# A change to a kernel

A Trainium2 kernel in Tile. Each change is traced through the code before it is run; then its result is given, and at the end why.

## The inputs

The reference program's inputs, by name, type and shape:

~~~text
L0_attn_hidden_states: float32 [16, 512, 256]
L0_attn_W_in: float32 [256, 1024]
L0_attn_conv_w: float32 [4, 512]
L0_attn_conv_b: float32 [512]
L0_attn_W_x: float32 [512, 48]
L0_attn_W_dt: float32 [16, 512]
L0_attn_b_dt: float32 [512]
L0_attn_A_log: float32 [512, 16]
L0_attn_D: float32 [512]
L0_attn_W_out: float32 [512, 256]
L0_ffn_w_gate: float32 [704, 256]
L0_ffn_w_up: float32 [704, 256]
L0_ffn_w_down: float32 [256, 704]
L1_attn_Wq: float32 [256, 256]
L1_attn_bq: float32 [256]
L1_attn_Wk: float32 [256, 256]
L1_attn_bk: float32 [256]
L1_attn_Wv: float32 [256, 256]
L1_attn_bv: float32 [256]
L1_attn_Wo: float32 [256, 256]
L1_attn_bo: float32 [256]
L1_ffn_base_w: float32 [256, 256]
L1_ffn_base_b: float32 [256]
L1_ffn_lora_A: float32 [256, 8]
L1_ffn_lora_B: float32 [8, 8, 256]
L1_ffn_router_w: float32 [8, 256]
L1_ffn_router_b: float32 [8]
~~~

## The kernel

This version passes the check below. Parts that the changes do not touch are left out, as marked.

~~~python
from contextlib import ExitStack
import concourse.bass as bass
import concourse.tile as tile
from concourse import mybir
from concourse._compat import with_exitstack
from concourse.masks import make_identity
F32 = mybir.dt.float32
BF16 = mybir.dt.bfloat16
AF = mybir.ActivationFunctionType
ALU = mybir.AluOpType
AX = mybir.AxisListType
PSUM = bass.MemoryType.PSUM
P = 128
NB, SEQ, D = 16, 512, 256
NC4 = SEQ // P
KD = D // P
DFF = 704
KF = 6
BLK = 16
DI = 512
NDC = DI // P
NS = 16
DTR = 16
DCONV = 4
NH, HD = 16, 16
NE, NR = 8, 8
NX = NE * NR + 1
EPS = 1e-5
MASKED = -1e30
# ... lines 30 to 61 left out
):
    nc = tc.nc
    const = ctx.enter_context(tc.tile_pool(name="const", bufs=1))
    lnp = ctx.enter_context(tc.tile_pool(name="ln", bufs=2))
    ident = const.tile([P, P], F32, name="ident")
    make_identity(nc, ident)
    ones = const.tile([1, P], F32, name="ones")
    nc.gpsimd.memset(ones, 1.0)
    eps = const.tile([P, 1], F32, name="eps")
    nc.gpsimd.memset(eps, EPS)
    xs = []
    for b in range(NB):
        xb = const.tile([P, NC4, D], F32, name=f"x{b}", tag=f"x{b}")
        xs.append(xb)
    def load_x(b):
        nc.sync.dma_start(out=xs[b], in_=hidden[b].rearrange("(c p) d -> p c d", p=P))
    def store_x(b):
        nc.sync.dma_start(out=out[b].rearrange("(c p) d -> p c d", p=P), in_=xs[b])
    def layernorm(b):
        x = xs[b]
        st = lnp.tile([P, NC4, 6], F32, name="st", tag="st")
        mv = lnp.tile([P, NC4, 2], F32, name="mv", tag="mv")
        for c in range(NC4):
            nc.vector.bn_stats(out=st[:, c, :], in_=x[:, c, :])
            nc.vector.bn_aggr(out=mv[:, c, :], in_=st[:, c, :])
        sd = lnp.tile([P, NC4], F32, name="sd", tag="sd")
        nc.scalar.activation(sd, mv[:, :, 1], AF.Sqrt, bias=eps)
        rs = lnp.tile([P, NC4], F32, name="rs", tag="rs")
        nc.vector.reciprocal(rs, sd)
        xh = lnp.tile([P, NC4, D], F32, name="xh", tag="xh")
        for c in range(NC4):
            nc.vector.tensor_scalar(
                xh[:, c, :], x[:, c, :], mv[:, c, 0:1], rs[:, c : c + 1],
                op0=ALU.subtract, op1=ALU.mult,
            )
        return xh
    def transpose_seq(xh, dst, psum_pool, tag):
        for k in range(KD):
            pt = psum_pool.tile([P, SEQ], F32, name="pt", tag=tag)
            for c in range(NC4):
                nc.tensor.transpose(
                    pt[:, c * P : (c + 1) * P], xh[:, c, k * P : (k + 1) * P], ident
                )
            nc.scalar.copy(dst[:, k, :], pt)
    BIG = float(2 ** 22)
    def quantise(pool, src, dst, n):
# ... lines 108 to 110 left out
        ns = pool.tile([P, nb], F32, name="ns", tag="q_ns")
        nc.vector.tensor_reduce(
            ns, s3, axis=AX.X, op=ALU.max, apply_absolute_value=True
        )
        nc.vector.tensor_scalar(ns, ns, -1.0 / 6.0, -1e-12, op0=ALU.mult, op1=ALU.min)
        ri = pool.tile([P, nb], F32, name="ri", tag="q_ri")
        nc.vector.reciprocal(ri, ns)
        nc.vector.tensor_scalar(ri, ri, 2.0 ** -24 - 1.0, None, op0=ALU.mult)
        v = pool.tile([P, n], F32, name="v", tag="q_v")
        v3 = v.rearrange("p (n k) -> p n k", k=BLK)
        nc.vector.tensor_tensor(
            v3, s3, ri.unsqueeze(2).to_broadcast([P, nb, BLK]), op=ALU.mult
        )
        c = pool.tile([P, n], F32, name="c", tag="q_c")
        nc.scalar.activation(c, v, AF.Abs, scale=BIG)
        yield
        nc.vector.scalar_tensor_tensor(v, c, 1.5 * BIG, v, op0=ALU.max, op1=ALU.add)
        nc.vector.scalar_tensor_tensor(v, c, 1.5 * BIG, v, op0=ALU.max, op1=ALU.subtract)
        nc.vector.tensor_tensor(
            d3, v3, ns.unsqueeze(2).to_broadcast([P, nb, BLK]), op=ALU.mult
        )
    def ffn_weights(wpool):
        wgT = wpool.tile([P, KD, DFF], F32, name="wgT")
        wuT = wpool.tile([P, KD, DFF], F32, name="wuT")
        wdT = wpool.tile([P, KF, D], F32, name="wdT")
        with tc.tile_pool(name="wq", bufs=1) as wq, tc.tile_pool(
            name="wq_ps", bufs=2, space=PSUM
        ) as wps:
            nfull = DFF // P
            rest = DFF - nfull * P
            for src, dst in ((w_gate, wgT), (w_up, wuT)):
                raw = wq.tile([P, KF, D], F32, name="raw", tag="raw", bufs=2)
                nc.vector.memset(raw[:, nfull, :], 0.0)
                nc.sync.dma_start(
                    out=raw[:, :nfull, :],
                    in_=src[: nfull * P, :].rearrange("(c p) k -> p c k", p=P),
                )
                nc.sync.dma_start(out=raw[:rest, nfull, :], in_=src[nfull * P :, :])
                q = wq.tile([P, KF, D], F32, name="q", tag="q", bufs=2)
                for _ in quantise(
                    wq, raw.rearrange("p c k -> p (c k)"),
                    q.rearrange("p c k -> p (c k)"), KF * D,
                ):
                    pass
                for k in range(KD):
                    for c0, c1 in ((0, 4), (4, KF)):
                        pt = wps.tile([P, 4, P], F32, name="pt", tag="pt")
                        for c in range(c0, c1):
                            nc.tensor.transpose(
                                pt[:, c - c0, :], q[:, c, k * P : (k + 1) * P], ident
                            )
                        w = min(c1 * P, DFF) - c0 * P
                        nc.scalar.copy(
                            dst[:, k, c0 * P : c0 * P + w],
                            pt.rearrange("p c f -> p (c f)")[:, :w],
                        )
            raw = wq.tile([P, KD, DFF], F32, name="rawd", tag="raw", bufs=2)
            nc.sync.dma_start(out=raw, in_=w_down.rearrange("(c p) k -> p c k", p=P))
            q = wq.tile([P, KD, DFF], F32, name="qd", tag="q", bufs=2)
            for _ in quantise(
                wq, raw.rearrange("p c k -> p (c k)"),
                q.rearrange("p c k -> p (c k)"), KD * DFF,
            ):
                pass
            for f in range(KF):
                fw = min(P, DFF - f * P)
                pt = wps.tile([P, 4, P], F32, name="pt", tag="pt")
                for c in range(KD):
                    nc.tensor.transpose(
                        pt[:fw, c, :], q[:, c, f * P : f * P + fw], ident
                    )
                nc.scalar.copy(
                    wdT[:fw, f, :].rearrange("p (c m) -> p c m", c=KD), pt[:fw, :KD, :]
                )
        return wgT, wuT, wdT
    def ffn_phase(weights, first):
        wgT, wuT, wdT = weights
        HF = DFF // 2
        with tc.tile_pool(name="f", bufs=2) as fp, tc.tile_pool(
            name="f_ps", bufs=2, space=PSUM
        ) as ps:
            xTs, hs, hqs = {}, {}, {}
            def make_x(b):
                xh = layernorm(b)
                xq = fp.tile([P, NC4, D], F32, name="xq", tag="xq")
                yield from quantise(
                    fp, xh.rearrange("p c d -> p (c d)"),
                    xq.rearrange("p c d -> p (c d)"), NC4 * D,
                )
                yield
                xT = fp.tile([P, KD, SEQ], F32, name="xT", tag="xT")
                transpose_seq(xq, xT, ps, "tr")
                xTs[b] = xT
            def make_h(b, pair, j):
                xT, h = xTs[b], hs[b, pair]
                c = pair * 2 + j
                for half in range(2):
                    cols = slice(half * HF, (half + 1) * HF)
                    g = ps.tile([P, HF], F32, name="g", tag="g")
                    u = ps.tile([P, HF], F32, name="u", tag="u")
# ... lines 211 to 216 left out
                    sl = fp.tile([P, HF], F32, name="sl", tag="sl", bufs=3)
                    nc.scalar.activation(sl, g, AF.Silu)
                    nc.vector.tensor_tensor(h[:, j, cols], sl, u, op=ALU.mult)
            def quantise_h(b, pair):
                h = hs.pop((b, pair))
                hq = fp.tile([P, 2, DFF], F32, name="hq", tag="hq")
                hqs[b, pair] = hq
                yield from quantise(
                    fp, h.rearrange("p c f -> p (c f)"),
                    hq.rearrange("p c f -> p (c f)"), 2 * DFF,
                )
            def make_o(b, pair, j):
                hq = hqs[b, pair]
                c = pair * 2 + j
                hT = fp.tile([P, KF, P], F32, name="hT", tag="hT")
                for f0, f1 in ((0, 4), (4, KF)):
                    pt = ps.tile([P, 4, P], F32, name="pt", tag="tr")
# ... lines 234 to 243 left out
                o = ps.tile([P, D], F32, name="o", tag="o")
# ... lines 245 to 259 left out
            units = [(b, pair) for b in range(NB) for pair in range(2)]
            ahead = iter(())
            for n in range(len(units) + 2):
                H = units[n] if n < len(units) else None
                Q = units[n - 1] if 0 <= n - 1 < len(units) else None
                O = units[n - 2] if n >= 2 else None
                if H and H[1] == 0:
                    if first and H[0] + 3 < NB:
                        load_x(H[0] + 3)
                    ahead = make_x(H[0] + 1) if H[0] + 1 < NB else iter(())
                quant = quantise_h(*Q) if Q else iter(())
                if H:
                    hs[H] = fp.tile([P, 2, DFF], F32, name="h", tag="h")
                    make_h(*H, 0)
                next(quant, None)
                if O:
                    make_o(*O, 0)
                next(ahead, None)
                if H:
                    make_h(*H, 1)
                next(quant, None)
                if O:
                    make_o(*O, 1)
                    del hqs[O]
                next(ahead, None)
    def mamba_phase():
        with tc.tile_pool(name="mw", bufs=1) as mw, tc.tile_pool(
            name="m1", bufs=1
        ) as m1, tc.tile_pool(name="m2", bufs=2) as m2, tc.tile_pool(
            name="m_y", bufs=1, space=PSUM
        ) as ps_y, tc.tile_pool(name="m_c", bufs=1, space=PSUM) as ps_c, tc.tile_pool(
            name="m_da", bufs=2, space=PSUM
        ) as ps_da, tc.tile_pool(name="m_ps", bufs=1, space=PSUM) as ps, tc.tile_pool(
            name="m_d", bufs=2, space=bass.MemoryType.DRAM
        ) as md:
            w_in = mw.tile([P, KD, 2 * DI], F32, name="w_in")
            nc.sync.dma_start(out=w_in, in_=W_in.rearrange("(k p) f -> p k f", p=P))
            PW = 80
            w_x = mw.tile([P, NDC, PW], F32, name="w_x")
            nc.vector.memset(w_x, 0.0)
            wx_src = W_x.rearrange("(c p) f -> p c f", p=P)
            for i in range(3):
                nc.sync.dma_start(
                    out=w_x[:, :, 32 * i : 32 * i + 16],
                    in_=wx_src[:, :, 16 * i : 16 * (i + 1)],
                )
            w_dt = mw.tile([DTR, DI], F32, name="w_dt")
            nc.sync.dma_start(out=w_dt, in_=W_dt)
            w_out = mw.tile([P, NDC, D], F32, name="w_out")
            nc.sync.dma_start(out=w_out, in_=W_out.rearrange("(c p) f -> p c f", p=P))
            cw = mw.tile([P, NDC, DCONV], F32, name="cw")
            nc.sync.dma_start(out=cw, in_=conv_wT.rearrange("(c p) k -> p c k", p=P))
            a_neg = mw.tile([P, NDC, NS], F32, name="a_neg")
            nc.sync.dma_start(out=a_neg, in_=A_log.rearrange("(c p) n -> p c n", p=P))
            nc.scalar.activation(a_neg, a_neg, AF.Exp)
            nc.vector.tensor_scalar(a_neg, a_neg, -1.0, None, op0=ALU.mult)
            vecs = {}
            for name, src in (("cb", conv_b), ("bdt", b_dt), ("dsk", D_skip)):
                t = mw.tile([P, NDC], F32, name=name)
                nc.sync.dma_start(out=t, in_=src.rearrange("(c p) -> p c", p=P))
                vecs[name] = t
            dskd = mw.tile([P, NDC, P], F32, name="dskd")
            for c in range(NDC):
                nc.vector.tensor_scalar(
                    dskd[:, c, :], ident, vecs["dsk"][:, c : c + 1], None, op0=ALU.mult
                )
            state, xTs, brows = {}, {}, {}
            def in_proj(xT, f):
                p = ps.tile([P, SEQ], F32, name="p", tag="mm")
                for k in range(KD):
                    nc.tensor.matmul(
                        p, lhsT=w_in[:, k, f * P : (f + 1) * P], rhs=xT[:, k, :],
                        start=(k == 0), stop=(k == KD - 1),
                    )
                return p
            def fetch_b(b, n):
                t = m2.tile([P, SEQ], F32, name="bt", tag="bt", bufs=3)
                nc.sync.dma_start(
                    out=t, in_=state[b][4][n : n + 1, :].to_broadcast([P, SEQ])
                )
                brows[b, n] = t
            def prepare(b):
                xh = layernorm(b)
                yield
                xT = m1.tile([P, KD, SEQ], F32, name="xT", tag="xT", bufs=2)
                transpose_seq(xh, xT, ps, "mm")
                xTs[b] = xT
                yield
                u = m1.tile([P, NDC, SEQ], F32, name="u", tag="u")
                for c in range(NDC):
                    xp = m1.tile([P, SEQ + DCONV - 1], F32, name="xp", tag="xp", bufs=2)
                    nc.gpsimd.memset(xp[:, : DCONV - 1], 0.0)
                    p = in_proj(xT, c)
                    nc.scalar.copy(xp[:, DCONV - 1 :], p)
                    nc.vector.tensor_scalar(
                        u[:, c, :], xp[:, :SEQ], cw[:, c, 0:1], None, op0=ALU.mult
                    )
                    for k in range(1, DCONV):
                        nc.vector.scalar_tensor_tensor(
                            u[:, c, :], xp[:, k : k + SEQ], cw[:, c, k : k + 1], u[:, c, :],
                            op0=ALU.mult, op1=ALU.add,
                        )
                    yield
                for c in range(NDC):
                    nc.scalar.activation(
                        u[:, c, :], u[:, c, :], AF.Silu, bias=vecs["cb"][:, c : c + 1]
                    )
                if b:
                    gate(b - 1)
                yield
                pp = ps.tile([PW, SEQ], F32, name="pp", tag="mm")
                for c in range(NDC):
                    nc.tensor.matmul(
                        pp, lhsT=w_x[:, c, :], rhs=u[:, c, :],
                        start=(c == 0), stop=(c == NDC - 1),
                    )
                proj = m2.tile([PW, SEQ], F32, name="proj", tag="proj")
                nc.scalar.copy(proj, pp)
                bd = md.tile([NS, SEQ], F32, name="bd", tag="bd")
                nc.sync.dma_start(out=bd, in_=proj[32 : 32 + NS, :])
                yield
                dt = m2.tile([P, NDC, SEQ], F32, name="dt", tag="dt")
                dtu = m2.tile([P, NDC, SEQ], F32, name="dtu", tag="dtu")
                for c in range(NDC):
                    p = ps.tile([P, SEQ], F32, name="p", tag="mm")
                    nc.tensor.matmul(
                        p, lhsT=w_dt[:, c * P : (c + 1) * P], rhs=proj[:DTR, :],
                        start=True, stop=True,
                    )
                    bdt = vecs["bdt"][:, c : c + 1]
                    nc.scalar.activation(dt[:, c, :], p, AF.Relu, bias=bdt)
                    e = dtu[:, c, :]
                    nc.scalar.activation(e, p, AF.Abs, bias=bdt)
                    nc.scalar.activation(e, e, AF.Exp, scale=-1.0)
                    if c == 1:
                        yield
                yield
                for c in range(NDC):
                    e = dtu[:, c, :]
                    lg = m1.tile([P, SEQ], F32, name="lg", tag="lg", bufs=2)
                    nc.scalar.activation(lg, e, AF.Ln, bias=1.0)
                    w1 = m1.tile([P, SEQ], F32, name="w1", tag="w1", bufs=2)
                    nc.vector.tensor_scalar(
                        w1, e, 1.0, 1.0, op0=ALU.add, op1=ALU.subtract
                    )
                    nc.vector.scalar_tensor_tensor(
                        lg, w1, 0.0, lg, op0=ALU.is_gt, op1=ALU.mult
                    )
                    nc.gpsimd.tensor_tensor(w1, e, w1, op=ALU.subtract)
                    nc.gpsimd.tensor_tensor(lg, lg, w1, op=ALU.add)
                    nc.gpsimd.tensor_tensor(dt[:, c, :], dt[:, c, :], lg, op=ALU.add)
                    nc.gpsimd.tensor_tensor(e, dt[:, c, :], u[:, c, :], op=ALU.mult)
                    if c == 1:
                        yield
                state[b] = (u, proj, dt, dtu, bd)
            zss = {}
            def gate(b):
                xT = xTs.pop(b)
                zs = m1.tile([P, NDC, SEQ], F32, name="zs", tag="zs")
                for c in range(NDC):
                    p = in_proj(xT, NDC + c)
                    nc.scalar.activation(zs[:, c, :], p, AF.Silu)
                zss[b] = zs
            def finish(b, y):
                zs = zss.pop(b)
                del state[b]
                for half in range(2):
                    cs = slice(2 * half, 2 * half + 2)
                    nc.vector.tensor_tensor(
                        zs[:, cs, :], zs[:, cs, :], y[:, cs, :], op=ALU.mult
                    )
                for t in range(0, NC4, 2):
                    o = ps.tile([P, 2, D], F32, name="o", tag="mm")
                    for j in range(2):
                        for c in range(NDC):
                            nc.tensor.matmul(
                                o[:, j, :], lhsT=zs[:, c, (t + j) * P : (t + j + 1) * P],
                                rhs=w_out[:, c, :], start=(c == 0), stop=(c == NDC - 1),
                            )
                    xc = xs[b][:, t : t + 2, :]
                    nc.vector.tensor_tensor(xc, xc, o, op=ALU.add)
            def c_row(b, n):
                proj = state[b][1]
                p = ps_c.tile([P, SEQ], F32, name="cp", tag="cp")
                nc.tensor.matmul(
                    p, lhsT=ident[64 : 64 + NS, 64 + n : 65 + n].to_broadcast([NS, P]),
                    rhs=proj[64 : 64 + NS, :], start=True, stop=True,
                )
                return p
            for _ in prepare(0):
                pass
            for n in range(2):
                fetch_b(0, n)
            for b in range(NB):
                ahead = prepare(b + 1) if b + 1 < NB else iter(())
                u, _, dt, dtu, _ = state[b]
                y = ps_y.tile([P, NDC, SEQ], F32, name="y", tag="y")
                for c in range(NDC):
                    nc.tensor.matmul(
                        y[:, c, :], lhsT=dskd[:, c, :], rhs=u[:, c, :], start=True, stop=False
                    )
                late = None
                def weigh(h, half, n, cp):
                    nc.vector.tensor_tensor(
                        h, h, cp.unsqueeze(1).to_broadcast([P, 2, SEQ]), op=ALU.mult
                    )
                    for j in range(2):
                        nc.tensor.matmul(
                            y[:, 2 * half + j, :], lhsT=ident, rhs=h[:, j, :],
                            start=False, stop=(n == NS - 1),
                        )
                for n in range(NS):
                    if n + 2 < NS:
                        fetch_b(b, n + 2)
                    bs = brows.pop((b, n))
                    cp = None
                    for half in range(2):
                        cs = slice(2 * half, 2 * half + 2)
                        bx = m2.tile([P, 2, SEQ], F32, name="bx", tag="bx")
                        nc.gpsimd.tensor_tensor(
                            bx, dtu[:, cs, :],
                            bs.unsqueeze(1).to_broadcast([P, 2, SEQ]), op=ALU.mult,
                        )
                        h = m2.tile([P, 2, SEQ], F32, name="h", tag="h", bufs=3)
                        for j in range(2):
                            c = 2 * half + j
                            da = ps_da.tile([P, SEQ], F32, name="da", tag="da")
                            nc.scalar.activation(
                                da, dt[:, c, :], AF.Exp, scale=a_neg[:, c, n : n + 1]
                            )
                            nc.vector.tensor_tensor_scan(
                                h[:, j, :], da, bx[:, j, :], 0.0, op0=ALU.mult, op1=ALU.add
                            )
                        if late:
                            weigh(*late)
                        if half == 0:
                            cp = c_row(b, n)
                        late = (h, half, n, cp)
                    next(ahead, None)
                weigh(*late)
                for _ in ahead:
                    pass
                if b + 1 < NB:
                    for n in range(2):
                        fetch_b(b + 1, n)
                else:
                    gate(b)
                finish(b, y)
    def lora_weights(wpool):
        wb = wpool.tile([P, KD, D], F32, name="lw_base")
        nc.sync.dma_start(out=wb, in_=base_wT.rearrange("(k p) f -> p k f", p=P))
        wr = wpool.tile([P, KD, NE + NR], F32, name="lw_small")
        nc.sync.dma_start(
            out=wr[:, :, :NE], in_=router_wT.rearrange("(k p) f -> p k f", p=P)
        )
        nc.sync.dma_start(
            out=wr[:, :, NE:], in_=lora_A.rearrange("(k p) f -> p k f", p=P)
        )
        lb = wpool.tile([NX, D], F32, name="lw_B")
        nc.sync.dma_start(out=lb[: NE * NR, :], in_=lora_B.rearrange("e r d -> (e r) d"))
        nc.vector.tensor_scalar(
            lb[: NE * NR, :], lb[: NE * NR, :], 2.0, None, op0=ALU.mult
        )
        nc.sync.dma_start(out=lb[NE * NR :, :], in_=base_b.unsqueeze(0))
        br = wpool.tile([1, NE + NR], F32, name="lw_br")
        nc.vector.memset(br, 0.0)
        nc.sync.dma_start(out=br[:, :NE], in_=router_b.unsqueeze(0))
        return wb, wr, lb, br
    def lora_phase(weights, last):
        wb, wr, lb, br = weights
        with tc.tile_pool(name="l", bufs=2) as lp, tc.tile_pool(
            name="l_ps", bufs=2, space=PSUM
        ) as ps:
            def part_g(b):
                xh = layernorm(b)
                xT = lp.tile([P, KD, SEQ], F32, name="xT", tag="xT")
                transpose_seq(xh, xT, ps, "tr")
                sm = ps.tile([P, NC4, NE + NR], F32, name="sm", tag="sm")
                for c in range(NC4):
                    for k in range(KD):
                        nc.tensor.matmul(
                            sm[:, c, :], lhsT=xT[:, k, c * P : (c + 1) * P],
                            rhs=wr[:, k, :], start=(k == 0), stop=False,
                        )
                    nc.tensor.matmul(sm[:, c, :], lhsT=ones, rhs=br, start=False, stop=True)
                s = lp.tile([P, NC4, NE + NR], F32, name="s", tag="s")
                nc.vector.tensor_copy(s, sm)
                lg, mid = s[:, :, :NE], s[:, :, NE:]
                mx = lp.tile([P, NC4], F32, name="mx", tag="mx")
                nc.vector.tensor_reduce(mx, lg, axis=AX.X, op=ALU.max)
                ex = lp.tile([P, NC4, NE], F32, name="ex", tag="ex")
# ... lines 551 to 556 left out
                gt = lp.tile([P, NC4, NE], BF16, name="gt", tag="gt")
# ... lines 558 to 560 left out
                cb = lp.tile([P, NC4, NX], F32, name="cb", tag="cb")
# ... lines 562 to 569 left out
            def part_o(b, xT, cb):
                pt = ps.tile([NX, SEQ], F32, name="pt", tag="ct")
# ... lines 572 to 575 left out
                cT = lp.tile([NX, SEQ], F32, name="cT", tag="cT")
                nc.scalar.copy(cT, pt)
                for c in range(NC4):
                    o = ps.tile([P, D], F32, name="o", tag="o")
# ... lines 580 to 597 left out
    def attn_phase():
        RS, RM = HD, HD + 1
        NJ = NH // 4
        HV = HD + 1
        VW = NH * HV + 16
        EOFF = (0, 512, 896, 1152)
        EW = 1280
        with tc.tile_pool(name="aw", bufs=1) as aw, tc.tile_pool(
            name="a", bufs=2
        ) as ap, tc.tile_pool(name="a_s", bufs=3, space=PSUM) as ps_s, tc.tile_pool(
            name="a_ps", bufs=2, space=PSUM
        ) as ps:
            wqk = []
            for name, w in (("q", Wq), ("k", Wk)):
                t = aw.tile([P, KD, NH, 32], F32, name=f"w{name}")
# ... lines 613 to 620 left out
            for name, w in (("v", Wv), ("o", Wo)):
                t = aw.tile([P, KD, D], F32, name=f"w{name}")
                nc.sync.dma_start(out=t, in_=w.rearrange("(k p) f -> p k f", p=P))
                wvo.append(t)
            bvb = aw.tile([P, D], F32, name="bvb")
            nc.sync.dma_start(out=bvb, in_=bv.unsqueeze(0).to_broadcast([P, D]))
            bob = aw.tile([P, D], F32, name="bob")
            nc.sync.dma_start(out=bob, in_=bo.unsqueeze(0).to_broadcast([P, D]))
            bq_t = aw.tile([P, NJ], F32, name="bq_t")
            nc.vector.memset(bq_t, 0.0)
            bk_t = aw.tile([P, NJ], F32, name="bk_t")
# ... lines 632 to 637 left out
            prow = aw.tile([P, 1], F32, name="prow")
# ... lines 639 to 645 left out
            is_s = aw.tile([P, 1], F32, name="is_s")
            nc.vector.tensor_scalar(is_s, prow, float(RS), None, op0=ALU.is_equal)
            neg_m = aw.tile([P, 1], F32, name="neg_m")
# ... lines 649 to 652 left out
            slope = aw.tile([P, NJ], F32, name="slope")
# ... lines 654 to 660 left out
            pos = aw.tile([P, SEQ], F32, name="pos")
# ... lines 662 to 665 left out
            kadd = aw.tile([P, NJ, SEQ], F32, name="kadd")
# ... lines 667 to 671 left out
            id16 = aw.tile([P, P], BF16, name="id16")
            nc.vector.tensor_copy(id16, ident)
            mask = aw.tile([P, P], BF16, name="mask")
# ... lines 675 to 679 left out
            mask_k = aw.tile([P, P], BF16, name="mask_k")
# ... lines 681 to 686 left out
            for r in range(3):
                if r < 2:
                    mx = aw.tile([P, NC4, 4, 32], F32, name=f"mx{r}")
                    nc.gpsimd.memset(mx, 0.0)
                    mxs.append(mx)
                va = aw.tile([P, NC4, VW], F32, name=f"va{r}")
# ... lines 693 to 695 left out
            def project(b):
# ... lines 697 to 700 left out
                xT = ap.tile([P, KD, SEQ], F32, name="xT", tag="xT")
                transpose_seq(xh, xT, ps, "mm")
                yield
                for half in range(2):
                    p = ps.tile([P, 2, D], F32, name="p", tag="mm")
# ... lines 706 to 722 left out
                for j in range(NJ):
                    cols = slice(j * P, (j + 1) * P)
                    p = ps.tile([P, SEQ], F32, name="p", tag="mm")
# ... lines 726 to 730 left out
                    q = ap.tile([P, SEQ], F32, name="q", tag="q", bufs=6)
# ... lines 732 to 736 left out
                    p = ps.tile([P, SEQ], F32, name="p", tag="mm")
# ... lines 738 to 742 left out
                    kk = ap.tile([P, SEQ], F32, name="kk", tag="kk", bufs=6)
# ... lines 744 to 746 left out
            def peak_step(b, j, part, pair):
                q, k = qs[b, j], ks[b, j]
                mx = mxs[(b * NJ + j) % 2]
                s = ps_s.tile([P, 2, SEQ], F32, name="s", tag="s")
# ... lines 751 to 772 left out
            def peak_rows(b, j):
                mx = mxs[(b * NJ + j) % 2]
                p = ps.tile([P, SEQ], F32, name="p", tag="mm")
                for t in range(NC4):
                    nc.tensor.transpose(
                        p[:, t * P : (t + 1) * P],
                        mx[:, t, :, :].rearrange("p i e -> p (i e)"), ident,
                    )
                q = qs[b, j]
                nc.vector.tensor_tensor(q, q, p, op=ALU.add)
            def weigh_step(b, j, part, pair, eT):
                q, k = qs[b, j], ks[b, j]
                s = ps_s.tile([P, 2, SEQ], F32, name="s", tag="s")
# ... lines 786 to 809 left out
            def apply_part(b, j, eT, o, chunks):
                va = vas[b % 3]
                for c in chunks:
                    for i in range(4):
                        h = 4 * j + i
                        nc.tensor.matmul(
                            o[32 * i : 32 * i + 32, c * P :],
                            lhsT=va[:, c, h * HV : h * HV + 32],
                            rhs=eT[:, i, EOFF[c] : EOFF[c] + SEQ - c * P],
                            start=(c == 0), stop=(c == NC4 - 1),
                        )
            def divide(j, o, os):
                oT = ap.tile([P, SEQ], F32, name="oT", tag="oT")
                nc.scalar.copy(oT, o)
                yield
                p = ps.tile([P, NC4, 4, 32], F32, name="p", tag="mm")
# ... lines 826 to 830 left out
                ri = ap.tile([P, NC4, 4], F32, name="ri", tag="ri")
# ... lines 832 to 838 left out
            def close(b, os):
                oT = ap.tile([P, KD, SEQ], F32, name="oTk", tag="oTk", bufs=1)
                for k in range(KD):
                    p = ps.tile([P, SEQ], F32, name="p", tag="mm")
# ... lines 843 to 848 left out
                for half in range(2):
                    r = ps.tile([P, 2, D], F32, name="r", tag="mm")
# ... lines 851 to 865 left out
            def aside(n):
                for _ in range(n):
                    while side:
                        if next(side[0], side) is side:
                            side.pop(0)
                            continue
                        break
                    else:
                        next(ahead, None)
            for u in range(len(units) + 2):
                A = units[u] if u < len(units) else None
                C = units[u - 1] if 0 <= u - 1 < len(units) else None
                Dn = units[u - 2] if u >= 2 else None
                if A and A[1] == 0:
                    for _ in ahead:
                        pass
                    ahead = project(A[0] + 1) if A[0] + 1 < NB else iter(())
                steps = [(part, pair) for part in range(3) for pair in range(2)]
                if C:
                    eTs[C] = ap.tile([P, 4, EW], F32, name="eT", tag="eT")
                if Dn:
                    if Dn[1] == 0:
                        oss[Dn[0]] = ap.tile([P, NC4, D], F32, name="os", tag="os")
                    o = ps.tile([P, SEQ], F32, name="o", tag="mm")
                    apply_part(*Dn, eTs[Dn], o, (0, 1))
                for n, (part, pair) in enumerate(steps):
                    if A:
                        peak_step(*A, part, pair)
                    if n == 0:
                        if C:
                            peak_rows(*C)
                        if Dn:
                            apply_part(*Dn, eTs[Dn], o, (2, 3))
                            side.append(divide(Dn[1], o, oss[Dn[0]]))
                            aside(1)
                            del eTs[Dn]
                            if Dn[1] == NJ - 1:
                                side.append(close(Dn[0], oss.pop(Dn[0])))
                    if C:
                        weigh_step(*C, part, pair, eTs[C])
# ... lines 906 to 909 left out
    with tc.tile_pool(name="fw", bufs=1) as fw:
        weights = ffn_weights(fw)
        ffn_phase(weights, True)
        mamba_phase()
        ffn_phase(weights, False)
    lw = ctx.enter_context(tc.tile_pool(name="lw", bufs=1))
    weights = lora_weights(lw)
    lora_phase(weights, False)
    attn_phase()
    lora_phase(weights, True)
_INS = [
    "L0_attn_hidden_states",
# ... lines 922 to 948 left out
_TRANSPOSED = {"L0_attn_conv_w", "L1_ffn_base_w", "L1_ffn_router_w"}
_OUTS = [((NB, SEQ, D), "float32")]
def kernel(**inputs):
# ... lines 952 to 958 left out
    for name in _INS:
# ... lines 960 to 962 left out
        args.append(
            nc.dram_tensor(
# ... lines 965 to 967 left out
    for i, (shape, dtype) in enumerate(_OUTS):
        dt = _mybir.dt.from_np(_np.dtype(dtype))
        args.append(nc.dram_tensor(f"out_{i}_dram", shape, dt, kind="ExternalOutput").ap())
# ... lines 971 to 976 left out
~~~

## The check

Each version is built for the chip and then run in the instruction-level simulator with its race detector on. The run must end, and the outputs must be finite and agree with the reference within bounds. A version can fail by a data race, a semaphore race, a deadlock, NaN or inf, wrong values, a read of memory that it has not written, or a refusal by the build. The simulator fills memory that was never written with NaN and refuses most reads of bytes that still belong to an earlier tile. Tile gives a tile its slot at its first write; tiles of one tag take their slots in the order in which the code first writes them, while other ready work may be reordered; a deadlock over slots is found when the kernel is built. The race detector takes semaphore waits and drains, with what follows from them, as order. Queue order serves between TensorE's matmuls and transposes, except in the row-tile case below; on another engine it does not order a compute instruction's write after an earlier compute instruction's read, whatever the distance. It also counts as data races, when nothing orders them, two engines on one PSUM bank and 32-partition quadrant, reads included; two matmuls from different row tiles of one tiling mode into one bank and quadrant; and two Pool instructions in which different Q7 cores both read or both write the same 16 partitions, the cores being counted from each operand's start partition. A wait on an engine's compute instruction covers its earlier compute instructions. Most reads of SBUF or PSUM bytes last written under another tensor's name are refused, padding included.

## Change 1, to the kernel above

~~~diff
--- before.py
+++ after.py
@@ -133,6 +133,7 @@
         wgT = wpool.tile([P, KD, DFF], F32, name="wgT")
         wuT = wpool.tile([P, KD, DFF], F32, name="wuT")
         wdT = wpool.tile([P, KF, D], F32, name="wdT")
+        nc.vector.memset(wdT[64:, KF - 1, :], 0.0)
         with tc.tile_pool(name="wq", bufs=1) as wq, tc.tile_pool(
             name="wq_ps", bufs=2, space=PSUM
         ) as wps:
@@ -292,10 +293,16 @@
         ) as ps_da, tc.tile_pool(name="m_ps", bufs=1, space=PSUM) as ps, tc.tile_pool(
             name="m_d", bufs=2, space=bass.MemoryType.DRAM
         ) as md:
+            def act(out, in_, func, **kw):
+                return tc.keep_in_program_order(nc.scalar.activation(out, in_, func, **kw))
+            def exp_set():
+                tc.keep_in_program_order(
+                    nc.scalar.preload_act_table_set("natural_log_exp_and_others")
+                )
+            exp_set()
             w_in = mw.tile([P, KD, 2 * DI], F32, name="w_in")
             nc.sync.dma_start(out=w_in, in_=W_in.rearrange("(k p) f -> p k f", p=P))
-            PW = 80
-            w_x = mw.tile([P, NDC, PW], F32, name="w_x")
+            w_x = mw.tile([P, NDC, P], F32, name="w_x")
             nc.vector.memset(w_x, 0.0)
             wx_src = W_x.rearrange("(c p) f -> p c f", p=P)
             for i in range(3):
@@ -303,15 +310,16 @@
                     out=w_x[:, :, 32 * i : 32 * i + 16],
                     in_=wx_src[:, :, 16 * i : 16 * (i + 1)],
                 )
-            w_dt = mw.tile([DTR, DI], F32, name="w_dt")
-            nc.sync.dma_start(out=w_dt, in_=W_dt)
+            w_dt = mw.tile([P, DI], F32, name="w_dt")
+            nc.vector.memset(w_dt, 0.0)
+            nc.sync.dma_start(out=w_dt[:DTR, :], in_=W_dt)
             w_out = mw.tile([P, NDC, D], F32, name="w_out")
             nc.sync.dma_start(out=w_out, in_=W_out.rearrange("(c p) f -> p c f", p=P))
             cw = mw.tile([P, NDC, DCONV], F32, name="cw")
             nc.sync.dma_start(out=cw, in_=conv_wT.rearrange("(c p) k -> p c k", p=P))
             a_neg = mw.tile([P, NDC, NS], F32, name="a_neg")
             nc.sync.dma_start(out=a_neg, in_=A_log.rearrange("(c p) n -> p c n", p=P))
-            nc.scalar.activation(a_neg, a_neg, AF.Exp)
+            act(a_neg, a_neg, AF.Exp)
             nc.vector.tensor_scalar(a_neg, a_neg, -1.0, None, op0=ALU.mult)
             vecs = {}
             for name, src in (("cb", conv_b), ("bdt", b_dt), ("dsk", D_skip)):
@@ -319,13 +327,25 @@
                 nc.sync.dma_start(out=t, in_=src.rearrange("(c p) -> p c", p=P))
                 vecs[name] = t
             dskd = mw.tile([P, NDC, P], F32, name="dskd")
+            cwd = mw.tile([P, NDC, DCONV, P], F32, name="cwd")
             for c in range(NDC):
                 nc.vector.tensor_scalar(
                     dskd[:, c, :], ident, vecs["dsk"][:, c : c + 1], None, op0=ALU.mult
                 )
-            state, xTs, brows = {}, {}, {}
+                for k in range(DCONV):
+                    nc.vector.tensor_scalar(
+                        cwd[:, c, k, :], ident, cw[:, c, k : k + 1], None, op0=ALU.mult
+                    )
+            xps = []
+            for i in range(2):
+                xp = mw.tile([P, SEQ + DCONV - 1], F32, name=f"xp{i}")
+                nc.gpsimd.memset(xp[:, : DCONV - 1], 0.0)
+                xps.append(xp)
+            state, xTs, zss, brows, norms = {}, {}, {}, {}, {}
+            def mm():
+                return ps.tile([P, SEQ], F32, name="p", tag="mm")
             def in_proj(xT, f):
-                p = ps.tile([P, SEQ], F32, name="p", tag="mm")
+                p = mm()
                 for k in range(KD):
                     nc.tensor.matmul(
                         p, lhsT=w_in[:, k, f * P : (f + 1) * P], rhs=xT[:, k, :],
@@ -338,88 +358,123 @@
                     out=t, in_=state[b][4][n : n + 1, :].to_broadcast([P, SEQ])
                 )
                 brows[b, n] = t
+            def stats(b):
+                x = xs[b]
+                st = m1.tile([P, NC4, 6], F32, name="st", tag="st")
+                mv = m1.tile([P, NC4, 2], F32, name="mv", tag="mv", bufs=2)
+                for c in range(NC4):
+                    nc.vector.bn_stats(out=st[:, c, :], in_=x[:, c, :])
+                    nc.vector.bn_aggr(out=mv[:, c, :], in_=st[:, c, :])
+                norms[b] = mv
+            def norm_scale(b):
+                mv = norms[b]
+                r = m1.tile([P, NC4], F32, name="r", tag="r")
+                act(r, mv[:, :, 1], AF.Ln, bias=eps)
+                act(r, r, AF.Exp, scale=-0.5)
+                v = m1.tile([P, NC4], F32, name="v", tag="v")
+                g = m1.tile([P, NC4], F32, name="g", tag="g")
+                nm = m1.tile([P, NC4], F32, name="nm", tag="nm")
+                nc.gpsimd.tensor_scalar(v, mv[:, :, 1], EPS, None, op0=ALU.add)
+                nc.gpsimd.tensor_tensor(g, r, r, op=ALU.mult)
+                nc.gpsimd.tensor_tensor(g, g, v, op=ALU.mult)
+                nc.gpsimd.tensor_scalar(g, g, -0.5, 1.5, op0=ALU.mult, op1=ALU.add)
+                nc.gpsimd.tensor_tensor(r, r, g, op=ALU.mult)
+                nc.gpsimd.tensor_tensor(nm, mv[:, :, 0], r, op=ALU.mult)
+                nc.gpsimd.tensor_scalar(nm, nm, -1.0, None, op0=ALU.mult)
+                norms[b] = (r, nm)
             def prepare(b):
-                xh = layernorm(b)
+                if b not in norms:
+                    stats(b)
+                    yield
+                norm_scale(b)
+                yield
+                r, nm = norms.pop(b)
+                xh = m1.tile([P, NC4, D], F32, name="xh", tag="xh")
+                for c in range(NC4):
+                    act(
+                        xh[:, c, :], xs[b][:, c, :], AF.Identity,
+                        bias=nm[:, c : c + 1], scale=r[:, c : c + 1],
+                    )
                 yield
                 xT = m1.tile([P, KD, SEQ], F32, name="xT", tag="xT", bufs=2)
-                transpose_seq(xh, xT, ps, "mm")
+                for k in range(KD):
+                    p = mm()
+                    for c in range(NC4):
+                        nc.tensor.transpose(
+                            p[:, c * P : (c + 1) * P], xh[:, c, k * P : (k + 1) * P], ident
+                        )
+                    yield
+                    act(xT[:, k, :], p, AF.Copy)
                 xTs[b] = xT
-                yield
                 u = m1.tile([P, NDC, SEQ], F32, name="u", tag="u")
                 for c in range(NDC):
-                    xp = m1.tile([P, SEQ + DCONV - 1], F32, name="xp", tag="xp", bufs=2)
-                    nc.gpsimd.memset(xp[:, : DCONV - 1], 0.0)
                     p = in_proj(xT, c)
-                    nc.scalar.copy(xp[:, DCONV - 1 :], p)
-                    nc.vector.tensor_scalar(
-                        u[:, c, :], xp[:, :SEQ], cw[:, c, 0:1], None, op0=ALU.mult
-                    )
-                    for k in range(1, DCONV):
-                        nc.vector.scalar_tensor_tensor(
-                            u[:, c, :], xp[:, k : k + SEQ], cw[:, c, k : k + 1], u[:, c, :],
-                            op0=ALU.mult, op1=ALU.add,
-                        )
                     yield
-                for c in range(NDC):
-                    nc.scalar.activation(
-                        u[:, c, :], u[:, c, :], AF.Silu, bias=vecs["cb"][:, c : c + 1]
-                    )
+                    xp = xps[c % 2]
+                    act(xp[:, DCONV - 1 :], p, AF.Copy)
+                    p = mm()
+                    for k in range(DCONV):
+                        nc.tensor.matmul(
+                            p, lhsT=cwd[:, c, k, :], rhs=xp[:, k : k + SEQ],
+                            start=(k == 0), stop=(k == DCONV - 1),
+                        )
+                    yield
+                    act(u[:, c, :], p, AF.Identity, bias=vecs["cb"][:, c : c + 1])
                 if b:
-                    gate(b - 1)
-                yield
-                pp = ps.tile([PW, SEQ], F32, name="pp", tag="mm")
+                    zs = m1.tile([P, NDC, SEQ], F32, name="zs", tag="zs")
+                    xTz = xTs.pop(b - 1)
+                    for c in range(NDC):
+                        p = in_proj(xTz, NDC + c)
+                        yield
+                        act(zs[:, c, :], p, AF.Copy)
+                if b + 1 < NB:
+                    stats(b + 1)
+                act(u, u, AF.Silu)
+                if b:
+                    act(zs, zs, AF.Silu)
+                    zss[b - 1] = zs
+                exp_set()
+                p = mm()
                 for c in range(NDC):
                     nc.tensor.matmul(
-                        pp, lhsT=w_x[:, c, :], rhs=u[:, c, :],
+                        p, lhsT=w_x[:, c, :], rhs=u[:, c, :],
                         start=(c == 0), stop=(c == NDC - 1),
                     )
-                proj = m2.tile([PW, SEQ], F32, name="proj", tag="proj")
-                nc.scalar.copy(proj, pp)
+                yield
+                proj = m2.tile([P, SEQ], F32, name="proj", tag="proj")
+                act(proj, p, AF.Copy)
                 bd = md.tile([NS, SEQ], F32, name="bd", tag="bd")
                 nc.sync.dma_start(out=bd, in_=proj[32 : 32 + NS, :])
-                yield
                 dt = m2.tile([P, NDC, SEQ], F32, name="dt", tag="dt")
                 dtu = m2.tile([P, NDC, SEQ], F32, name="dtu", tag="dtu")
-                for c in range(NDC):
-                    p = ps.tile([P, SEQ], F32, name="p", tag="mm")
-                    nc.tensor.matmul(
-                        p, lhsT=w_dt[:, c * P : (c + 1) * P], rhs=proj[:DTR, :],
-                        start=True, stop=True,
-                    )
-                    bdt = vecs["bdt"][:, c : c + 1]
-                    nc.scalar.activation(dt[:, c, :], p, AF.Relu, bias=bdt)
-                    e = dtu[:, c, :]
-                    nc.scalar.activation(e, p, AF.Abs, bias=bdt)
-                    nc.scalar.activation(e, e, AF.Exp, scale=-1.0)
-                    if c == 1:
+                state[b] = (u, proj, dt, dtu, bd)
+                for half in range(2):
+                    cs = slice(2 * half, 2 * half + 2)
+                    for c in (2 * half, 2 * half + 1):
+                        p = mm()
+                        nc.tensor.matmul(
+                            p, lhsT=w_dt[:, c * P : (c + 1) * P], rhs=proj,
+                            start=True, stop=True,
+                        )
                         yield
-                yield
-                for c in range(NDC):
-                    e = dtu[:, c, :]
-                    lg = m1.tile([P, SEQ], F32, name="lg", tag="lg", bufs=2)
-                    nc.scalar.activation(lg, e, AF.Ln, bias=1.0)
-                    w1 = m1.tile([P, SEQ], F32, name="w1", tag="w1", bufs=2)
-                    nc.vector.tensor_scalar(
-                        w1, e, 1.0, 1.0, op0=ALU.add, op1=ALU.subtract
-                    )
+                        bdt = vecs["bdt"][:, c : c + 1]
+                        act(dt[:, c, :], p, AF.Relu, bias=bdt)
+                        act(dtu[:, c, :], p, AF.Abs, bias=bdt)
+                    e = dtu[:, cs, :]
+                    w = m1.tile([P, 2, SEQ], F32, name="w", tag="w")
+                    lg = m1.tile([P, 2, SEQ], F32, name="lg", tag="lg")
+                    act(e, e, AF.Exp, scale=-1.0)
+                    act(w, e, AF.Identity, bias=1.0)
+                    act(lg, w, AF.Ln)
                     nc.vector.scalar_tensor_tensor(
-                        lg, w1, 0.0, lg, op0=ALU.is_gt, op1=ALU.mult
-                    )
-                    nc.gpsimd.tensor_tensor(w1, e, w1, op=ALU.subtract)
-                    nc.gpsimd.tensor_tensor(lg, lg, w1, op=ALU.add)
-                    nc.gpsimd.tensor_tensor(dt[:, c, :], dt[:, c, :], lg, op=ALU.add)
-                    nc.gpsimd.tensor_tensor(e, dt[:, c, :], u[:, c, :], op=ALU.mult)
-                    if c == 1:
-                        yield
-                state[b] = (u, proj, dt, dtu, bd)
-            zss = {}
-            def gate(b):
-                xT = xTs.pop(b)
-                zs = m1.tile([P, NDC, SEQ], F32, name="zs", tag="zs")
-                for c in range(NDC):
-                    p = in_proj(xT, NDC + c)
-                    nc.scalar.activation(zs[:, c, :], p, AF.Silu)
-                zss[b] = zs
+                        lg, w, 1.0, lg, op0=ALU.is_gt, op1=ALU.mult
+                    )
+                    nc.vector.scalar_tensor_tensor(
+                        w, w, 1.0, e, op0=ALU.subtract, op1=ALU.subtract
+                    )
+                    nc.gpsimd.tensor_tensor(lg, lg, w, op=ALU.subtract)
+                    nc.gpsimd.tensor_tensor(dt[:, cs, :], dt[:, cs, :], lg, op=ALU.add)
+                    nc.gpsimd.tensor_tensor(e, dt[:, cs, :], u[:, cs, :], op=ALU.mult)
             def finish(b, y):
                 zs = zss.pop(b)
                 del state[b]
@@ -439,17 +494,16 @@
                     xc = xs[b][:, t : t + 2, :]
                     nc.vector.tensor_tensor(xc, xc, o, op=ALU.add)
             def c_row(b, n):
-                proj = state[b][1]
                 p = ps_c.tile([P, SEQ], F32, name="cp", tag="cp")
                 nc.tensor.matmul(
-                    p, lhsT=ident[64 : 64 + NS, 64 + n : 65 + n].to_broadcast([NS, P]),
-                    rhs=proj[64 : 64 + NS, :], start=True, stop=True,
+                    p, lhsT=ident[:, 64 + n : 65 + n].to_broadcast([P, P]),
+                    rhs=state[b][1], start=True, stop=True,
                 )
                 return p
             for _ in prepare(0):
                 pass
-            for n in range(2):
-                fetch_b(0, n)
+            fetch_b(0, 0)
+            fetch_b(0, 1)
             for b in range(NB):
                 ahead = prepare(b + 1) if b + 1 < NB else iter(())
                 u, _, dt, dtu, _ = state[b]
@@ -480,30 +534,33 @@
                             bx, dtu[:, cs, :],
                             bs.unsqueeze(1).to_broadcast([P, 2, SEQ]), op=ALU.mult,
                         )
-                        h = m2.tile([P, 2, SEQ], F32, name="h", tag="h", bufs=3)
+                        h = m2.tile([P, 2, SEQ], F32, name="h", tag="h", bufs=4)
                         for j in range(2):
                             c = 2 * half + j
                             da = ps_da.tile([P, SEQ], F32, name="da", tag="da")
-                            nc.scalar.activation(
-                                da, dt[:, c, :], AF.Exp, scale=a_neg[:, c, n : n + 1]
-                            )
+                            act(da, dt[:, c, :], AF.Exp, scale=a_neg[:, c, n : n + 1])
                             nc.vector.tensor_tensor_scan(
                                 h[:, j, :], da, bx[:, j, :], 0.0, op0=ALU.mult, op1=ALU.add
                             )
+                            if j == 0:
+                                next(ahead, None)
                         if late:
                             weigh(*late)
                         if half == 0:
                             cp = c_row(b, n)
                         late = (h, half, n, cp)
-                    next(ahead, None)
                 weigh(*late)
                 for _ in ahead:
                     pass
                 if b + 1 < NB:
-                    for n in range(2):
-                        fetch_b(b + 1, n)
+                    fetch_b(b + 1, 0)
+                    fetch_b(b + 1, 1)
                 else:
-                    gate(b)
+                    zs = m1.tile([P, NDC, SEQ], F32, name="zs", tag="zs")
+                    xTz = xTs.pop(b)
+                    for c in range(NDC):
+                        act(zs[:, c, :], in_proj(xTz, NDC + c), AF.Silu)
+                    zss[b] = zs
                 finish(b, y)
     def lora_weights(wpool):
         wb = wpool.tile([P, KD, D], F32, name="lw_base")
@@ -907,10 +964,24 @@
                         aside(1)
             while side:
                 aside(1)
+    fd = ctx.enter_context(
+        tc.tile_pool(name="fd", bufs=1, space=bass.MemoryType.DRAM)
+    )
+    kept = []
     with tc.tile_pool(name="fw", bufs=1) as fw:
         weights = ffn_weights(fw)
+        for i, w in enumerate(weights):
+            d = fd.tile([P, w.shape[1], w.shape[2]], F32, name=f"wd{i}")
+            nc.sync.dma_start(out=d, in_=w)
+            kept.append(d)
         ffn_phase(weights, True)
-        mamba_phase()
+    mamba_phase()
+    with tc.tile_pool(name="fw2", bufs=1) as fw:
+        weights = []
+        for i, d in enumerate(kept):
+            w = fw.tile([P, d.shape[1], d.shape[2]], F32, name=f"wk{i}")
+            nc.sync.dma_start(out=w, in_=d)
+            weights.append(w)
         ffn_phase(weights, False)
     lw = ctx.enter_context(tc.tile_pool(name="lw", bufs=1))
     weights = lora_weights(lw)
~~~

### Trace

**1. Hunks in order.**
- `ffn_weights`: memset of `wdT[64:, 5, :]`.
- `act` and `exp_set` keep ScalarE work in program order; `w_x` widens from 80 to 128 columns.
- `w_dt` grows to 128 rows, zeroed, then loaded into `[:16]`.
- New `cwd` [128,4,4,128], two fixed tiles `xp0` and `xp1`, and `mm()` on tag "mm" (one bank).
- `stats` and `norm_scale` replace `layernorm`: m1 tags st, mv (bufs 2), r, v, g, nm, xh.
- `prepare`: convolution on TensorE, `zs` built inline, `proj` 128 rows, softplus in halves (tags w, lg), yields between matmul and evacuation.
- `c_row` contracts over 128 rows.
- Scan loop: `h` bufs 4, `next(ahead)` at `j == 0`, last gate inline.
- Top level: weights stored to DRAM pool `fd`, reloaded into `fw2`.

**2. Weight round trip.** Does `dma_start(out=d, in_=w)` read unwritten bytes?
- `wgT` and `wuT`: (c0,c1)=(0,4) copies columns 0..511, and (4,6) gives w = 704−512 = 192, columns 512..703, for both k. All bytes are written.
- `wdT`: f=0..4 have fw=128; f=5 has fw = 704−640 = 64, so only partitions 0..63 are copied. The new `memset(wdT[64:, KF - 1, :], 0.0)` covers 64..127.
- Would `wd0..2` or `wk0..2` share one slot? `cb`, `bdt` and `dsk` come from one variable `t` in a bufs=1 pool and are live together in the setup. That is only possible if the tag follows `name=` where no `tag=` is given, so these distinct names do not share one slot.
- The reads in `make_h` and `make_o` are left out. The reload fills each tile whole, so any in-bounds read finds written data.

**3. SBUF in the mamba phase**, bytes per partition, small tiles rounded to 32.
- const: 512+512+32+65536 = 66592.
- ln: 2×(96+32+32+32+4096) = 8576.
- mw: w_in 8192, w_x 2048, w_dt 2048, w_out 4096, cw 64, a_neg 256, vecs 96, dskd 2048, cwd 8192, xp 2×2080, total 31200.
- m1: st 96, mv 64, r/v/g/nm 128, xh 4096, xT 8192, u 8192, zs 8192, w 4096, lg 4096, total 37152.
- m2: bt 6144, proj 4096, dt 16384, dtu 16384, bx 8192, h 16384, total 67584.
- Sum 211104. The Trainium skill, "SBUF — State Buffer", gives about 208 KiB usable, so about 1,700 bytes remain.
- The old phase, with `fw` still open, summed to 75168+17408+18080+36928+63488 = 211072. Growth is 32 bytes.

**4. PSUM.** y takes 4 banks, cp 1, da 2, mm 1: 8 of 8. Every `mm()` tile is 512 fp32, one bank, and each matmul output is at most 512 columns.

Can the single "mm" slot lock across a yield? After each `p = mm()` and its `yield`, the next statement in `prepare` is the `act` that reads `p`. Between those two points the scan loop allocates only bx, h, da, cp and bt. `finish` and the last gate take "mm" after `for _ in ahead: pass`. Every mm tile is therefore released by an instruction written before the next one's first write.

**5. Other slots, with ScalarE in program order.** A cycle needs a tile whose last access comes at or after its successor's first write in the code.
- `u` (1 slot): u(b) is last read by the `dskd` matmuls at the top of trip b; u(b+1) is first written inside the n loop.
- `zs` (1 slot): `prepare(1)` in trip 0 builds zs for b=0, and `finish(0)` consumes it before `prepare(2)` starts in trip 1. In trip 15 `ahead` is empty and the else branch writes zs after `finish(14)`.
- `xT` (2 slots): `prepare(8)` writes xT8 while xT7 is live; xT6 was read out in `prepare(7)`.
- `mv` (2 slots), r, nm, xh, w, lg: each is last read inside the `prepare` that used it.
- dt, dtu, proj (2 slots): b+1 is written while b is live; b−1 ended with trip b−1.
- Yields for 1 ≤ b ≤ 15: 1+1+2+8+4+1+4 = 21, against 32 calls per trip; the remainder drains regardless.

No cycle is found.

**6. Dictionaries.** `prepare(0)` runs `stats(0)` itself. Each `prepare(b)` runs `stats(b + 1)` up to b=14, so `norms[b]` holds `mv` on entry. `xTs.pop(b - 1)` covers 0..14 and the else branch pops 15. `stats(b + 1)` reads `xs[b+1]`, which is unchanged until `finish(b+1)`. `fetch_b(b + 1, 0)` follows the drain, after the write of `bd`.

**7. Norm values.** r = exp(−0.5·ln(var+eps)), then r·(1.5 − 0.5·v·r²), which is one Newton step for the inverse root. `nm` = −mean·r. The Trainium skill, "ScalarE: Activation LUTs", states that an activation computes func(scale·in + bias), so `xh` = (x − mean)·r. The Pool operands are all SBUF starting at partition 0, so each core meets only its own partitions.

**8. Convolution.** `cwd[:, c, k, :]` is diag(cw[:, c, k]), so the group sums cw_k·xp[:, k:k+512]; k=3 ends at column 514 of 515. Columns 0..2 are zeroed once under the names `xp0` and `xp1`, and `act(xp[:, DCONV - 1 :], p, AF.Copy)` never touches them. The rewrite at c=2 follows the c=0 matmul reads of the same tile, a dependency Tile tracks. The bias is added in the Identity, then `act(u, u, AF.Silu)` runs: silu(conv+cb) as before. `start=(k == 0)` opens each group.

**9. Widened contractions.** `w_x` is zeroed whole, so `proj` rows 16..31, 48..63 and 80..127 are written as 0, not NaN. `w_dt` rows 16..127 are zero and cancel the B and C rows. `ident[:, 64 + n : 65 + n]` broadcast over 128 columns selects row 64+n, at most 79. All matmuls of the phase now use the full 128 rows, which removes writes from partial row tiles.

**10. Softplus.** e = exp(−|x|), w = 1+e, lg = (w>1)·ln w, then w ← (w−1)−e and lg − w = lg + e − (w−1). The old code formed lg + (e − w1) with w1 = (e+1)−1, the same quantity. The first `scalar_tensor_tensor` reads `w` before the second overwrites it, and `e` is overwritten last by dt·u; these are tracked tile dependencies. Both SBUF inputs start at partition 0.

**11. Table sets.** The same ScalarE page names `natural_log_exp_and_others` as holding both exp and ln, and says the back end places a load before any activation that needs one, which serves the Silu calls. On `keep_in_program_order` and `preload_act_table_set` the Trainium skill does not say; nothing printed counts against them.

**12. Weighing.** No certain fault was found. The riskiest new access is the whole-tile store of `wdT`, closed by `memset(wdT[64:, KF - 1, :], 0.0)`. Next are the 128-row reads of `proj`, closed by the memsets of `w_x` and `w_dt`. What remains possible is a refusal by the build, from the thin SBUF margin or the two new calls, and after that rounding drift through the later quantiser. The version is expected to pass.

Verdict before the run: it passes the check (chance of passing: 72 in 100).

### Result

The version passed the check.

## Why change 1 passed

A near version read memory that it had not written, or went out of bounds:

~~~text
RuntimeError: Attempt to read data for sbuf tensor wdT_93 (id: 27) accessed memory that's partially uninitialized
~~~

From that version to this one:

~~~diff
--- before.py
+++ after.py
@@ -134,4 +134,5 @@
         wuT = wpool.tile([P, KD, DFF], F32, name="wuT")
         wdT = wpool.tile([P, KF, D], F32, name="wdT")
+        nc.vector.memset(wdT[64:, KF - 1, :], 0.0)
         with tc.tile_pool(name="wq", bufs=1) as wq, tc.tile_pool(
             name="wq_ps", bufs=2, space=PSUM
~~~

The most exposed new access is `nc.sync.dma_start(out=d, in_=w)`, which copies each weight tile whole to DRAM. For `wdT` [128, 6, 256], the copy loop sets `fw = min(P, DFF - f * P)`: 128 for f=0..4, and 704 − 640 = 64 for f=5. `wdT[:fw, f, :]` therefore leaves partitions 64..127 of chunk 5 unwritten, 64 × 256 values. The line `nc.vector.memset(wdT[64:, KF - 1, :], 0.0)` writes exactly that block, so every byte is written under the name `wdT` before the store.

The near version lacks only that line, and its message names `wdT_93` as "partially uninitialized". The message does not name the reader; it is likely the whole-tile store. The deciding rule is the check's, shown by the message: most reads of unwritten memory fail even when the values are never used.

The original kernel left the same block unwritten and passed because it had no whole-tile store; its reads in `make_o` are left out and evidently stayed inside the written part. `wgT` and `wuT` need no memset: their copies cover 512 + 192 = 704 columns. The 128-row reads of `proj` rest on the memsets of `w_x` and `w_dt`; removing those was not run. The pass settles nothing about the chip.

The trace in hindsight. Step 2 decided it, naming the memset. Step 8 stands: `vecs["cb"]` is loaded once for the phase and is the bias of the Identity in every `prepare`. Step 6 and the sums of step 3 (211104, 211072) recount correctly. Step 5 gives "1+1+2+8+4+1+4 = 21" for b from 1 to 15, which recounts to 21 and stands; its words "mv ... last read inside the `prepare` that used it" also stand. Step 2 inferred tags from `name=` and leaned on left-out reads in `make_h` and `make_o`; step 3 assumed 32-byte rounding. The result settles the SBUF margin, the two new calls and rounding drift.

To carry over. When a change adds a whole-tile DMA of a tile that was filled in pieces, list the partitions and columns each piece writes, above all a last chunk shorter than 128 partitions, and find the line that writes the remainder under that tile's name before the DMA.
